# Per-slot completion semaphores for the split-weight stores to DRAM in the head phase

A Trainium2 kernel in raw Bass, reviewed for correctness before it was run.

## The reference

~~~python
import numpy as np
import jax
import jax.numpy as jnp
def _softmax(x, axis=-1):
    return jax.nn.softmax(x, axis=axis)
def _gelu(x):
    return jax.nn.gelu(x, approximate=True)
def _silu(x):
    return jax.nn.silu(x)
def _sigmoid(x):
    return jax.nn.sigmoid(x)
def _layernorm(x, axis=-1, eps=1e-05):
    m = jnp.mean(x, axis=axis, keepdims=True)
    v = jnp.var(x, axis=axis, keepdims=True)
    return (x - m) / jnp.sqrt(v + eps)
def _scatter_add(tgt, idx, src, axis=0):
    return tgt.at[idx].add(src)
def _segment_sum(src, seg, n):
    return jax.ops.segment_sum(src, seg, n)
kernel_name = 'mk_xattn_ffn_d1_seqx_r4_ae9dfa'
def setup_inputs(seed: int=0):
    np.random.seed(seed)
    _w = jnp.asarray
    def _rec_inputs():
        import jax
        import jax.numpy as jnp
        _rk = jax.random.key(seed)
        x = -0.0002928 + 1 * jax.random.normal(jax.random.fold_in(_rk, 1), (1, 2048, 256), jnp.float32)
        _lenS = 2048 - jax.random.randint(jax.random.fold_in(_rk, 7), (1,), 0, max(1, 2048 // 4) + 1, jnp.int32)
        _lenS2 = 1601 - jax.random.randint(jax.random.fold_in(_rk, 8), (1,), 0, max(1, 1601 // 4) + 1, jnp.int32)
        _ctx_768P = jax.random.normal(jax.random.fold_in(_rk, 11), (1, 16, 192), jnp.float32)
        _ctx_768c = jax.random.dirichlet(jax.random.fold_in(_rk, 511), 0.3 * jnp.ones((16,), jnp.float32), (1, 1601))
        _ctx_768t = jnp.einsum('bsk,bkd->bsd', _ctx_768c, _ctx_768P)
        _ctx_768t = _ctx_768t * jax.lax.rsqrt(jnp.mean(jnp.square(_ctx_768t)) + 1e-12) * 0.953939
        ctx_768 = 2.09791e-05 + 1.00001 * (_ctx_768t + 0.3 * jax.random.normal(jax.random.fold_in(_rk, 611), (1, 1601, 192), jnp.float32))
        _validS = jnp.arange(2048)[None, :] < _lenS[:, None]
        _validS2 = jnp.arange(1601)[None, :] < _lenS2[:, None]
        _causal = jnp.tril(jnp.ones((2048, 2048), dtype=bool))
        mask_BxS2_bf1 = jnp.ones((1, 1601), dtype=bool)
        return (x, ctx_768, mask_BxS2_bf1)
    x, ctx_768, mask_BxS2_bf1 = _rec_inputs()
    def _L0_xattn_setup():
        import jax, jax.numpy as jnp
        import numpy as np
        import math
        B, N, M = (4, 256, 256)
        DIM, CTX_DIM = (256, 192)
        HEADS, DIM_HEAD = (16, 64)
        INNER = HEADS * DIM_HEAD
        def layer_norm(t, g, eps=1e-05):
            mean = jnp.mean(t, axis=-1, keepdims=True)
            var = jnp.mean((t - mean) ** 2, axis=-1, keepdims=True)
            return (t - mean) * jax.lax.rsqrt(var + eps) * g
        key = jax.random.key(seed)
        ks = jax.random.split(key, 8)
        return {'x': jax.random.normal(ks[0], (B, N, DIM), jnp.float32), 'context': jax.random.normal(ks[1], (B, M, CTX_DIM), jnp.float32), 'mask': jnp.ones((B, M), dtype=bool), 'g_norm': jnp.ones((DIM,), jnp.float32), 'null_kv': jax.random.normal(ks[2], (2, DIM_HEAD), jnp.float32), 'Wq': jax.random.normal(ks[3], (DIM, INNER), jnp.float32) * DIM ** (-0.5), 'Wkv': jax.random.normal(ks[4], (CTX_DIM, 2 * INNER), jnp.float32) * CTX_DIM ** (-0.5), 'Wout': jax.random.normal(ks[5], (INNER, DIM), jnp.float32) * INNER ** (-0.5), 'g_out': jnp.ones((DIM,), jnp.float32)}
    _L0_xattn_all = _L0_xattn_setup()
    _L0_xattn_in = {k: v for k, v in _L0_xattn_all.items() if k in ('g_norm', 'null_kv', 'Wq', 'Wkv', 'Wout', 'g_out')}
    del _L0_xattn_all
    def _L0_ffn_setup():
        import jax, jax.numpy as jnp
        import numpy as np
        import math
        D_IN = 256
        FEATURES = (1024, 1024, 256)
        BATCH, SEQ = (8, 512)
        def _conn_dense(kernel_bool, x):
            w = jnp.where(kernel_bool, jnp.float32(1.0), jnp.float32(-1.0))
            return x @ w
        key = jax.random.key(seed)
        kx, kk0, kk1, kk2 = jax.random.split(key, 4)
        x = jax.random.normal(kx, (BATCH, SEQ, D_IN), dtype=jnp.float32)
        k0 = jax.random.randint(kk0, (2 * D_IN, FEATURES[0]), 0, 2).astype(jnp.bool_)
        k1 = jax.random.randint(kk1, (FEATURES[0], FEATURES[1]), 0, 2).astype(jnp.bool_)
        k2 = jax.random.randint(kk2, (FEATURES[1], FEATURES[2]), 0, 2).astype(jnp.bool_)
        s0 = jnp.asarray(1.0 / math.sqrt(2 * D_IN), dtype=jnp.float32)
        s1 = jnp.asarray(1.0 / math.sqrt(FEATURES[0]), dtype=jnp.float32)
        s2 = jnp.asarray(1.0 / math.sqrt(FEATURES[1]), dtype=jnp.float32)
        return {'x': x, 'k0': k0, 'k1': k1, 'k2': k2, 's0': s0, 's1': s1, 's2': s2}
    _L0_ffn_all = _L0_ffn_setup()
    _L0_ffn_in = {k: v for k, v in _L0_ffn_all.items() if k in ('k0', 'k1', 'k2', 's0', 's1', 's2')}
    del _L0_ffn_all
    return {'x': x, 'ctx_768': ctx_768, 'mask_BxS2_bf1': mask_BxS2_bf1, 'L0_xattn_g_norm': _L0_xattn_in['g_norm'], 'L0_xattn_null_kv': _L0_xattn_in['null_kv'], 'L0_xattn_Wq': _L0_xattn_in['Wq'], 'L0_xattn_Wkv': _L0_xattn_in['Wkv'], 'L0_xattn_Wout': _L0_xattn_in['Wout'], 'L0_xattn_g_out': _L0_xattn_in['g_out'], 'L0_ffn_k0': _L0_ffn_in['k0'], 'L0_ffn_k1': _L0_ffn_in['k1'], 'L0_ffn_k2': _L0_ffn_in['k2'], 'L0_ffn_s0': _L0_ffn_in['s0'], 'L0_ffn_s1': _L0_ffn_in['s1'], 'L0_ffn_s2': _L0_ffn_in['s2']}
def reference(x, ctx_768, mask_BxS2_bf1, L0_xattn_g_norm, L0_xattn_null_kv, L0_xattn_Wq, L0_xattn_Wkv, L0_xattn_Wout, L0_xattn_g_out, L0_ffn_k0, L0_ffn_k1, L0_ffn_k2, L0_ffn_s0, L0_ffn_s1, L0_ffn_s2):
    import jax
    import jax.numpy as jnp
    def _L0_xattn_ref(x, context, mask, g_norm, null_kv, Wq, Wkv, Wout, g_out):
        import jax, jax.numpy as jnp
        import numpy as np
        import math
        B, N, M = (4, 256, 256)
        DIM, CTX_DIM = (256, 192)
        HEADS, DIM_HEAD = (16, 64)
        INNER = HEADS * DIM_HEAD
        def layer_norm(t, g, eps=1e-05):
            mean = jnp.mean(t, axis=-1, keepdims=True)
            var = jnp.mean((t - mean) ** 2, axis=-1, keepdims=True)
            return (t - mean) * jax.lax.rsqrt(var + eps) * g
        b = x.shape[0]
        scale = DIM_HEAD ** (-0.5)
        sqrt_scale = math.sqrt(scale)
        x = layer_norm(x, g_norm)
        q = x @ Wq
        kv = context @ Wkv
        k, v = jnp.split(kv, 2, axis=-1)
        def to_heads(t):
            return t.reshape(b, t.shape[1], HEADS, DIM_HEAD).transpose(0, 2, 1, 3)
        q, k, v = (to_heads(q), to_heads(k), to_heads(v))
        nk = jnp.broadcast_to(null_kv[0], (b, HEADS, 1, DIM_HEAD))
        nv = jnp.broadcast_to(null_kv[1], (b, HEADS, 1, DIM_HEAD))
        k = jnp.concatenate([nk, k], axis=2)
        v = jnp.concatenate([nv, v], axis=2)
        q = q * sqrt_scale
        k = k * sqrt_scale
        sim = jnp.einsum('bhid,bhjd->bhij', q, k)
        max_neg = -jnp.finfo(sim.dtype).max
        full_mask = jnp.pad(mask, ((0, 0), (1, 0)), constant_values=True)
        sim = jnp.where(full_mask[:, None, None, :], sim, max_neg)
        attn = jax.nn.softmax(sim.astype(jnp.float32), axis=-1).astype(sim.dtype)
        out = jnp.einsum('bhij,bhjd->bhid', attn, v)
        out = out.transpose(0, 2, 1, 3).reshape(b, -1, INNER)
        out = out @ Wout
        return layer_norm(out, g_out)
    def _L0_ffn_ref(x, k0, k1, k2, s0, s1, s2):
        import jax, jax.numpy as jnp
        import numpy as np
        import math
        D_IN = 256
        FEATURES = (1024, 1024, 256)
        BATCH, SEQ = (8, 512)
        def _conn_dense(kernel_bool, x):
            w = jnp.where(kernel_bool, jnp.float32(1.0), jnp.float32(-1.0))
            return x @ w
        h = jnp.concatenate([x, -x], axis=-1)
        h = s0 * _conn_dense(k0, h)
        h = jax.nn.relu(h) * 2
        h = s1 * _conn_dense(k1, h)
        h = jax.nn.relu(h) * 2
        h = s2 * _conn_dense(k2, h)
        return h
    x = x + _L0_xattn_ref(_layernorm(x, axis=-1), ctx_768, mask_BxS2_bf1, L0_xattn_g_norm, L0_xattn_null_kv, L0_xattn_Wq, L0_xattn_Wkv, L0_xattn_Wout, L0_xattn_g_out)
    x = x + _L0_ffn_ref(_layernorm(x, axis=-1), L0_ffn_k0, L0_ffn_k1, L0_ffn_k2, L0_ffn_s0, L0_ffn_s1, L0_ffn_s2)
    return x
_drawn_inputs = setup_inputs
def setup_inputs(seed=0):
    import zlib
    import numpy as np
    out = dict(_drawn_inputs(seed))
    spreads = {'L0_xattn_g_norm': (1.0, 0.2), 'L0_xattn_g_out': (1.0, 0.2)}
    factors = {'L0_xattn_null_kv': 8.0}
    for name, (base, spread) in spreads.items():
        noise = np.random.default_rng([zlib.crc32(name.encode()), seed]).standard_normal(out[name].shape)
        drawn = base * np.exp(spread * noise) if base else spread * noise
        out[name] = jnp.asarray(drawn.astype(out[name].dtype))
    for name, factor in factors.items():
        out[name] = (out[name] * factor).astype(out[name].dtype)
    return out
~~~

## The kernel before

This version failed with a semaphore race:

~~~text
SemaphoreRace: Pool (I-964) waits for semaphore $119 w_stored >= 32, which can be met by SP (I-214) (incremented it to 16), SP (I-215) (incremented it to 32) and also by SP (I-219) (incremented it to 48), SP (I-220) (incremented it to 64): on hardware the wait may pass after either.
~~~

Parts that the change does not touch are left out, as marked.

~~~python
from contextlib import ExitStack
from itertools import islice
import concourse.bass as bass
from concourse import mybir
F32 = mybir.dt.float32
F32R = mybir.dt.float32r
U8 = mybir.dt.uint8
ALU = mybir.AluOpType
ACT = mybir.ActivationFunctionType
AX = mybir.AxisListType
P = 128
SEQ, DIM = 2048, 256
CTX, CDIM = 1601, 192
HEADS, HD = 16, 64
INNER = HEADS * HD
PAIRS = HEADS // 2
QT = SEQ // P
QB, QW = 4, 512
DC = DIM // P
KEYS = CTX + 1
KT = (KEYS + P - 1) // P
KPAD = KT * P
NULL_TILE, NULL_ROW = CTX // P, CTX % P
CAUG = CDIM + 2
C1 = CAUG - P
KCH = KPAD // 4
MXW = 512
MXF = KEYS // MXW
MXR = KEYS - MXF * MXW
MXJ = 4 * MXF + 1
QH = QT // 2
SW = QW // 2
FF = 1024
FK = FF // P
EPS = 1e-5
SCALE = float(HD) ** -0.5
MASKED = -30000.0
STEPS = QB * KT
CYCLES = STEPS // 2
RING = 8
S_BUFS = 2
BY_VECTOR = {QB * PAIRS - 1: (5, 6, 7, 8)}
BY_TENSOR = {b: (12,) for b in range(QB * PAIRS - QB, QB * PAIRS - 1)} | {QB * PAIRS - 1: (11, 12)}
assert STEPS % 2 == 0 and (STEPS - RING // 2) % RING == 0
assert MXF == 3 and 0 < MXR and MXR % 2 == 0 and 4 * MXR <= 512 and KPAD % 4 == 0
CT_N = (KT + 1) // 2
XT_N = QT // 2
V_FIRST = 12
HEAD_BESIDE_Q = 9
V_CUT = 6 * P
PARTS = {0: [("T1", 0), ("T3", 0)], 1: [("W", 0)], 2: [("W", 1)], 3: [("T1", 1), ("T3", 1)]}
K_AT, Q_AT, MX_AT, L_AT, C_AT = (4, 5, 6, 10), (11, 14, 18, 19), (21, 3, 8, 16), (9, 15, 22, 2), (17, 18)
RECIP_AT = (11, 17, 24, 4)
HEAD_SA = 10
REST_AT = {0: 9, 1: 12, 2: 9, 3: 8}
W1_AT = {17: (0, 1, 2), 18: (3, 4, 5), 21: (6,), 22: (7,)}
W0_AT = {17: (0, 1), 18: (2, 3)}
ONE_SUM = QB * PAIRS - 2
ALL_BY_VECTOR = CYCLES * (PAIRS - 1) + 18
# ... lines 60 to 100 left out
PLAN_FIRST, X_FIRST, Y_FIRST, THIRD_FIRST = plan_pair(True, False)
PLAN, X_PAIR, Y_PAIR, THIRD_PAIR = plan_pair(False, False)
PLAN_LAST, X_LAST, Y_LAST, _ = plan_pair(False, True)
# ... lines 104 to 134 left out
HEAD, HEAD_X, HEAD_Y = plan_head()
# ... lines 136 to 171 left out
ROOT, ORDER = plan_chain()
CHAIN_N = len(ORDER)
# ... lines 174 to 177 left out
def xattn_ffn_kernel(nc, x, ctx_in, mask, g_norm, null_kv, wq, wkv, wout, g_out, k0, k1, k2, s0, s1, s2, out):
    wh_dram = nc.dram_tensor("wh_scratch", [PAIRS, P, 4, P], F32, kind="Internal").ap()
    wl_dram = nc.dram_tensor("wl_scratch", [PAIRS, P, 4, P], F32, kind="Internal").ap()
    v_dram = nc.dram_tensor("v_scratch", [PAIRS, P, KT, P], F32, kind="Internal").ap()
    o_dram = nc.dram_tensor("o_scratch", [PAIRS, P, SEQ], F32, kind="Internal").ap()
    s_dram = nc.dram_tensor("s_scratch", [PAIRS, QB, 2, QW], F32, kind="Internal").ap()
    m_dram = nc.dram_tensor("m_scratch", [PAIRS, QB, 2, QW], F32, kind="Internal").ap()
    r_dram = nc.dram_tensor("r_scratch", [PAIRS, QB, 2, QW], F32, kind="Internal").ap()
    with ExitStack() as es:
        def psum(name, shape):
            return es.enter_context(nc.psum_tensor(name, shape, F32))
        def sem(name):
            return es.enter_context(nc.semaphore(name))
# ... lines 191 to 266 left out
        nk, nkl = sb("nk", [1, P], region="head"), sb("nkl", [1, P], F32R, region="head")
        at["wrest"] = at["head"]
        wraw = sb("wraw", [P, 4, INNER], region="head")
        wrest = sb("wrest", [P, 4, INNER], F32R, region="wrest")
        assert at["head"] <= end_head
        k0raw = sb("k0raw", [P, 2 * DC, FF], U8, region="spent")
# ... lines 273 to 277 left out
        hf = [sb(f"hf{r}", [P, QW], region="spent") for r in range(2)]
        assert at["spent"] <= end_tail0, (at["spent"], end_tail0)
        xres = sb("xres", [P, QT, DIM], region="tail0")
        w0 = sb("w0", [P, DC, FF], F32R, region="tail0")
        w1 = [sb("w1_0", [P, FF], F32R, region="tail0")]
        cst = [sb(f"cst{r}", [P, 2, 6], region="tail0") for r in range(2)]
        cmv = [sb(f"cmv{r}", [P, 2, 2], region="tail0") for r in range(2)]
        cve = [sb(f"cve{r}", [P, 2], region="tail0") for r in range(2)]
        crs = [sb(f"crs{r}", [P, 2], region="tail0") for r in range(2)]
        assert at["tail0"] <= end_spent, (at["tail0"], end_spent)
        at["late"] = end_all
        attn = [sb(f"attn{r}", [P, DIM], region="spent") for r in range(2)]
        assert at["spent"] <= end_tail0, (at["spent"], end_tail0)
        at["odd"] = end_all + (FK - 2) * FF * 4
        w1 += [sb(f"w1_{k}", [P, FF], F32R, region="late") for k in range(1, FK)]
        otb = sb("otb", [P, PAIRS, QW], region="late")
        acc_d = sb("acc_d", [P, 2, QW], region="sum")
        fT = [sb(f"fT{m}", [P, QW], region="shift") for m in range(DC)]
        at["parts"] = end_all
        chi0, clo0, c1 = [sb(name, [P, KPAD], F32R, region="parts") for name in ("chi0", "clo0", "c1")]
        wst = [sb(f"wst{r}", [P, 4, P], F32R, region="parts") for r in range(2)]
        nkh = sb("nkh", [1, P], F32R, region="parts")
        assert at["parts"] <= at["odd"]
        at["xhi"] = at["odd"] + FF * 4
        xhi = sb("xhi", [P, DC, SEQ], F32R, region="xhi")
        assert at["xhi"] <= at["late"]
        at["wlo1"] = at["odd"]
        whi = [sb(f"whi{r}", [P, INNER], F32R, region="whi") for r in range(2)]
        wlo = [sb(f"wlo{r}", [P, INNER], F32R, region=f"wlo{r}") for r in range(2)]
        acc_odd = sb("acc_odd", [P, 2, QW], region="odd")
        assert at["late"] <= nc.sbuf_usable_end, (at["late"], nc.sbuf_usable_end)
        yhi = sb("yhi", [P, DC, QW], F32R, region="tail1")
        ylo = sb("ylo", [P, DC, QW], F32R, region="tail1")
        h0hi = sb("h0hi", [P, FK, QW], F32R, region="tail1")
        assert at["tail1"] <= end_early
        h0lo = sb("h0lo", [P, FK, QW], F32R, region="tail1")
        assert at["tail1"] <= end_early + 3 * 2 * QW * 4
        h1hi = sb("h1hi", [P, FK, QW], F32R, region="tail1")
        h1lo = sb("h1lo", [P, FK, QW], F32R, region="tail1")
        w2 = sb("w2", [P, FK, DIM], F32R, region="tail1")
        assert at["tail1"] <= end_all, (at["tail1"], end_all)
        ysb = [sb(f"ysb{r}", [P, DIM], region="raw") for r in range(2)]
        obuf = [sb(f"obuf{r}", [P, 2, DIM], region="raw") for r in range(2)]
        y0 = sb("y0", [P, 4, DIM], region="vp0")
        y0st = sb("y0st", [P, 4, 6], region="vp0")
        y0mv = [sb(f"y0mv{r}", [P, 4, 2], region="vp0") for r in range(2)]
        y0var = [sb(f"y0var{r}", [P, 4], region="vp0") for r in range(2)]
        y0nm = [sb(f"y0nm{r}", [P, 4], region="vp0") for r in range(2)]
        y0rs = [sb(f"y0rs{r}", [P, 4], region="vp0") for r in range(2)]
        ps_s = [psum(f"ps_s{r}", [P, 2, 512]) for r in range(S_BUFS)]
        ps_ox = psum("ps_ox", [P, 4, 512])
        ps_o = [ps_ox[:, 3 * r, :] for r in range(2)]
        ps_x = ps_ox[:, 1:3, :]
        ps_m = [ps_ox[:, 2 * r:2 * r + 2, :] for r in range(2)]
        ps_tr = ps_c = [ps_s[0][:, g, :] for g in range(2)]
        ps_v = [ps_s[1][:, g, :] for g in range(2)]
        ps_t = ps_o
        ps_f = [ps_x[:, 0, :], ps_x[:, 1, :], ps_s[1][:, 0, :]]
        ps_last = ps_s[1][:, 1, :]
        ld_ctx = [sem(f"ld_ctx{c}") for c in range(3)]
        ld_mask, ld_x, ld_g = sem("ld_mask"), [sem(f"ld_x{c}") for c in range(4)], sem("ld_g")
        ld_wv, ld_null_k = sem("ld_wv"), sem("ld_null_k")
        init = sem("init")
        v_hi, v_lo, v_null, v_rest = sem("v_hi"), sem("v_lo"), sem("v_null"), sem("v_rest")
        vp0_filled = sem("vp0_filled")
        ld_wraw, w_split, w_stored, x_hi, c1n_made = sem("ld_wraw"), sem("w_split"), sem("w_stored"), sem("x_hi"), sem("c1n_made")
        ld_nk, nk_split, ld_nulls = sem("ld_nk"), sem("nk_split"), sem("ld_nulls")
        ld_gn, gT_made, gcol_made = sem("ld_gn"), sem("gT_made"), sem("gcol_made")
        ident_made = sem("ident_made")
        clear_ctx = sem("clear_ctx")
        null_set = sem("null_set")
        maskf_made, maskT_made, m13_made, keybias_made = sem("maskf_made"), sem("maskT_made"), sem("m13_made"), sem("keybias_made")
        flag_made = sem("flag_made")
        ctx_masked = sem("ctx_masked")
        tr_made, tr_free = sem("tr_made"), sem("tr_free")
        vh_made, vh_free = sem("vh_made"), sem("vh_free")
        v_stored = [sem(f"v_stored{r}") for r in range(2)]
        ln_stats, ln_var, ln_sd, ln_rs, ln_out = sem("ln_stats"), sem("ln_var"), sem("ln_sd"), sem("ln_rs"), sem("ln_out")
        x_made, x_free, x_half_free = sem("x_made"), sem("x_free"), sem("x_half_free")
        y_job_made, y_job_free = sem("y_job_made"), sem("y_job_free")
        w_loaded = [sem(f"w_loaded{u}") for u in range(2)]
        v_loaded = [sem(f"v_loaded{u}") for u in range(2)]
        k_hi, k_lo, q_hi, q_lo = sem("k_hi"), sem("k_lo"), sem("q_hi"), sem("q_lo")
        shift_stored, shift_set = sem("shift_stored"), [sem(f"shift_set{qb}") for qb in range(QB)]
        seeded_v, seeded_a = sem("seeded_v"), sem("seeded_a")
        mx_made, row_made = sem("mx_made"), sem("row_made")
        s_made = sem("s_made")
        p_made = sem("p_made")
        pv_done = sem("pv_done")
        sums_p, sums_d = sem("sums_p"), sem("sums_d")
        o_copied = sem("o_copied")
        s_copied, s_stored, s_loaded = sem("s_copied"), sem("s_stored"), sem("s_loaded")
        rec_made, r_stored, r_loaded = sem("rec_made"), sem("r_stored"), sem("r_loaded")
        norm_done = sem("norm_done")
        o_stored = [sem(f"o_stored{r}") for r in range(2)]
        ld_raw, ld_wo, ld_gout, ld_res, ot_loaded = sem("ld_raw"), sem("ld_wo"), sem("ld_gout"), sem("ld_res"), sem("ot_loaded")
        s2_made, w0_made, w1_made, w2_made = sem("s2_made"), sem("w0_made"), sem("w1_made"), sem("w2_made")
        y0_stats, y0_var, y0_root, y0_scaled = sem("y0_stats"), sem("y0_var"), sem("y0_root"), sem("y0_scaled")
        y0_step = sem("y0_step")
        c_made, c_free = sem("c_made"), sem("c_free")
        t_made, t_free = sem("t_made"), sem("t_free")
        f_made, f_free = sem("f_made"), sem("f_free")
        h_made, h_free = sem("h_made"), sem("h_free")
        split_step = sem("split_step")
        cv_made, cve_made, crs_made = sem("cv_made"), sem("cve_made"), sem("crs_made")
        cstep = sem("cstep")
        stood = sem("stood")
        y_made, yhi_made, y_split = sem("y_made"), sem("yhi_made"), sem("y_split")
        fT_made = sem("fT_made")
        res_made = sem("res_made")
        out_stored = [sem(f"out_stored{r}") for r in range(2)]
        block = es.enter_context(nc.Block())
        def is_first(pair):
            return isinstance(pair[0], int) and pair[0] == 0
        def x_count(j, pair):
            if pair is None:
                return j
            return X_PAIR * pair[0] + HEAD_X + j
        def post_bank(c, plan):
            return ps_x if plan[c]["third"] is None else ps_m[third_bank(c)]
        def head_x(j):
            return ps_s[0] if j >= HEAD_BESIDE_Q and j % 2 == 0 else ps_x
        def y_count(j, pair):
            if pair is None:
                return j
            if is_first(pair):
                return HEAD_Y + j
            return Y_PAIR * pair[0] + (HEAD_Y + Y_FIRST - Y_PAIR) + j
        def y_bank(c, j, pair):
            return ps_o[j % 2] if pair is None else ps_o[spare_bank(c)[0]]
        def slot(u, s):
            return (STEPS * u + s) % RING
        FIRST_PAIR, LAST_PAIR = (0, 0, 0), (PAIRS - 1, (PAIRS - 1) // 2, (PAIRS - 1) % 2)
        def after(pair):
            if pair is None:
                return FIRST_PAIR
            n, half, u = pair
            return n + 1, half + u, 1 - u
        def pair_loop(eng, body):
            body(FIRST_PAIR, PLAN_FIRST, True, False)
            for n in range(1, PAIRS - 1):
                body((n, n // 2, n % 2), PLAN, False, False)
            body(LAST_PAIR, PLAN_LAST, False, True)
        def turns_before(b):
            return 0 if isinstance(b, int) and b == 0 else 8 * b - 4
        def blocks(n, qb):
            return QB * n + qb
        def load_pair_weights(eng, n, u):
            eng.dma_start(whp[:, :, :].bitcast(F32), wh_dram[n]).then_inc(w_loaded[u], 16)
            eng.dma_start(wlp[:, :, :].bitcast(F32), wl_dram[n, :, 0:3, :]).then_inc(w_loaded[u], 16)
            eng.dma_start(wln[0:CDIM - P, :].bitcast(F32), wl_dram[n, 0:CDIM - P, 3, :]).then_inc(w_loaded[u], 16)
        @block.sync
        def _(sp):
            half = NULL_TILE // 2
            for h in range(2):
                tiles = slice(h * half, (h + 1) * half)
                sp.dma_start(ctxA[:, tiles, 0:CDIM], ctx_in[0, h * half * P:(h + 1) * half * P, :].rearrange("(t p) c -> p t c", p=P)).then_inc(ld_ctx[h], 16)
            sp.wait_ge(clear_ctx, 2)
            sp.dma_start(mask8[0:NULL_TILE, :], mask[0, 0:NULL_TILE * P].rearrange("(t p) -> t p", p=P)).then_inc(ld_mask, 16)
            sp.dma_start(mask8[NULL_TILE:KT, 0:NULL_ROW], mask[:, NULL_TILE * P:CTX]).then_inc(ld_mask, 16)
            sp.dma_start(ctxA[0:NULL_ROW, NULL_TILE, 0:CDIM], ctx_in[0, NULL_TILE * P:CTX, :]).then_inc(ld_ctx[2], 16)
            sp.dma_start(grow[:, :], g_norm.rearrange("(c p) -> c p", p=P)).then_inc(ld_gn, 16)
            def load_x(c):
                sp.dma_start(xs[:, 4 * c:4 * c + 4, :], x[0, c * QW:(c + 1) * QW, :].rearrange("(t p) d -> p t d", p=P)).then_inc(ld_x[c], 16)
            load_x(0)
            sp.wait_ge(init, 4)
            row = CDIM - P
            sp.dma_start(wkp1[row:row + 1, :].rearrange("a (h d) -> a h d", h=2),
                         null_kv[0:1, :].unsqueeze(1).broadcast_to([1, 2, HD])).then_inc(ld_null_k, 16)
            sp.dma_start(wkp0[:, :], wkv[0:P, 0:P]).then_inc(w_loaded[0], 16)
            sp.dma_start(wkp1[0:CDIM - P, :], wkv[P:CDIM, 0:P]).then_inc(w_loaded[0], 16)
            sp.dma_start(wraw[:, 0:DC, :], wq[:, :].rearrange("(c p) n -> p c n", p=P)).then_inc(w_loaded[0], 16)
            load_x(1)
            sp.dma_start(wv0[:, :], wkv[0:P, INNER:2 * INNER]).then_inc(ld_wv, 16)
            for r in range(2):
                sp.dma_start(wv1[rows(r), :], wkv[P:CDIM, INNER:2 * INNER]).then_inc(ld_wv, 16)
            load_x(2)
            load_x(3)
            sp.dma_start(wraw[:, 2, :], wkv[0:P, 0:INNER]).then_inc(ld_wraw, 16)
            for r in range(2):
                sp.dma_start(wraw[rows(r), 3, :], wkv[P:CDIM, 0:INNER]).then_inc(ld_wraw, 16)
            sp.dma_start(nk[:, :].rearrange("a (h d) -> a h d", h=2),
                         null_kv[0:1, :].unsqueeze(1).broadcast_to([1, 2, HD])).then_inc(ld_nk, 16)
            for c, s in enumerate((s0, s1, s2)):
                sp.dma_start(scol[:, c:c + 1], s.unsqueeze(0).broadcast_to([P, 1])).then_inc(ld_g, 16)
            def store_weights(n):
                sp.wait_ge(w_split, 2 * n + 2)
                sp.dma_start(wh_dram[n], wst[n % 2][:, :, :].bitcast(F32)).then_inc(w_stored, 16)
                sp.dma_start(wl_dram[n], wrest[:, :, n * P:(n + 1) * P].bitcast(F32)).then_inc(w_stored, 16)
            def store_v(kt):
                sp.wait_ge(vh_free, 2 * (kt + 1))
                keys = slice(0, NULL_ROW if kt == NULL_TILE else P)
                sp.dma_start(v_dram[:, keys, kt, :].rearrange("r p d -> p r d"),
                             vsb[kt % 2][keys, :].rearrange("p (r d) -> p r d", d=P)).then_inc(v_stored[kt % 2], 16)
                if kt < PAIRS - 1:
                    store_weights(kt + 1)
                if kt == NULL_TILE:
                    sp.dma_start(v_dram[:, NULL_ROW + 1:P, kt, :].rearrange("r p d -> p r d"),
                                 vsb[kt % 2][NULL_ROW + 1:P, :].rearrange("p (r d) -> p r d", d=P)).then_inc(v_rest, 16)
            def store_shift(n, qb):
                b = blocks(n, qb)
                sp.wait_ge(row_made, b + 1)
                sp.dma_start(m_dram[n, qb].rearrange("g (t w) -> (g t) w", w=P), rowbuf[qb % 2][:, :]).then_inc(shift_stored, 16)
            def spread_shift(n, qb):
                b = blocks(n, qb)
                sp.wait_ge(shift_stored, 16 * (b + 1))
                if b >= 2:
                    by_vector, by_scalar = seeds_until(KT * (b - 1) - 1)
                    sp.wait_ge(seeded_v, by_vector)
                    sp.wait_ge(seeded_a, by_scalar)
                sp.dma_start(shift[qb % 2][:, :, :], m_dram[n, qb].unsqueeze(0).broadcast_to([P, 2, QW])).then_inc(shift_set[qb], 16)
            def set_shift(n, qb):
                store_shift(n, qb)
                spread_shift(n, qb)
            def store_sums(n, qb):
                b = blocks(n, qb)
                sp.wait_ge(s_copied, b + 1)
                for g in range(2):
                    sp.dma_start(s_dram[n, qb, g].rearrange("(h w) -> h w", w=SW), s_sb[g * HD:g * HD + HD:32, :]).then_inc(s_stored, 16)
            def spread_sums(n, qb):
                b = blocks(n, qb)
                sp.wait_ge(s_stored, 32 * (b + 1))
                sp.dma_start(s8[:, :], s_dram[n, qb].rearrange("g (p w) -> (g p) w", w=8)).then_inc(s_loaded, 16)
            def store_rec(n, qb):
                b = blocks(n, qb)
                sp.wait_ge(rec_made, b + 1)
                sp.dma_start(r_dram[n, qb].rearrange("g (p w) -> (g p) w", w=8), r8[:, :]).then_inc(r_stored, 16)
            def spread_rec(n, qb):
                b = blocks(n, qb)
                sp.wait_ge(r_stored, 16 * (b + 1))
                for g in range(2):
                    sp.dma_start(rb[rows(g), :], r_dram[n, qb, g, :].unsqueeze(0).broadcast_to([HD, QW])).then_inc(r_loaded, 16)
            def store_o(n, qb):
                sp.wait_ge(norm_done, blocks(n, qb) + 1)
                sp.dma_start(o_dram[n, :, qb * QW:(qb + 1) * QW], o_sb[qb % 2][:, :]).then_inc(o_stored[qb % 2], 16)
            for g in range(2):
                sp.dma_start(v_dram[:, NULL_ROW, NULL_TILE, rows(g)],
                             null_kv[1:2, :].broadcast_to([PAIRS, HD])).then_inc(v_null, 16)
            sp.wait_ge(nk_split, 2)
            sp.dma_start(wln[row:row + 1, :].bitcast(F32), nkh[:, :].bitcast(F32)).then_inc(ld_nulls, 16)
            sp.dma_start(wln[row + 1:row + 2, :].bitcast(F32), nkl[:, :].bitcast(F32)).then_inc(ld_nulls, 16)
            stores = 1
            for _, job in HEAD:
                if job[0] == "V" and job[1] % 2 and job[2]:
                    store_v(job[1] // 2)
                    stores += 1
                    if stores == 1:
                        spread_shift(0, 0)
                elif job[0] == "MX":
                    store_shift(0, 0)
                    stores = 0
            sp.wait_ge(vp0_filled, KT)
            sp.dma_start(vp[0][NULL_ROW:NULL_ROW + 1, NULL_TILE, :].rearrange("a (h d) -> a h d", h=2),
                         null_kv[1:2, :].unsqueeze(1).broadcast_to([1, 2, HD])).then_inc(v_loaded[0], 16)
            for r in range(2):
                sp.wait_ge(v_stored[r], 16 * ((KT + 1 - r) // 2))
            sp.wait_ge(v_rest, 16)
            sp.wait_ge(v_null, 32)
            sp.wait_ge(w_stored, 32 * (PAIRS - 1))
            def load_ot(b):
                sp.dma_start(otb[:, :, :], o_dram[:, :, bass.ds(b * QW, QW)].rearrange("k p q -> p k q")).then_inc(ot_loaded, 16)
            def body(pair, plan, first, last):
                n, half, u = pair
                nn, nhalf, nu = after(pair)
                if not last:
                    sp.wait_ge(q_lo, QB * (n + 1))
                    sp.wait_ge(k_lo, 4 * (n + 1))
                    load_pair_weights(sp, nn, nu)
                if not first:
                    store_o(n - 1, 2)
                    sp.wait_ge(pv_done, RING + STEPS * n)
                if not last:
                    sp.dma_start(vp[nu][:, :, :], v_dram[nn]).then_inc(v_loaded[nu], 16)
                if not first:
                    store_sums(n - 1, 3)
                    spread_sums(n - 1, 3)
                set_shift(n, 1)
                if not first:
                    store_rec(n - 1, 3)
                    spread_rec(n - 1, 3)
                    store_o(n - 1, 3)
                store_sums(n, 0)
                spread_sums(n, 0)
                set_shift(n, 2)
                store_rec(n, 0)
                spread_rec(n, 0)
                store_o(n, 0)
                if last:
                    sp.wait_ge(o_stored[0], 16 * (2 * PAIRS - 1))
                    load_ot(0)
                store_sums(n, 1)
                spread_sums(n, 1)
                set_shift(n, 3)
                store_rec(n, 1)
                spread_rec(n, 1)
                store_o(n, 1)
                if last:
                    sp.wait_ge(y0_var, 2)
                    sp.wait_ge(o_stored[1], 16 * (2 * PAIRS - 1))
                    load_ot(1)
                store_sums(n, 2)
                spread_sums(n, 2)
                if not last:
                    set_shift(nn, 0)
                store_rec(n, 2)
                spread_rec(n, 2)
                if last:
                    store_o(n, 2)
                    store_sums(n, 3)
                    spread_sums(n, 3)
                    store_rec(n, 3)
                    spread_rec(n, 3)
                    store_o(n, 3)
            pair_loop(sp, body)
            def store_out(b):
                for h in range(2):
                    sp.wait_ge(res_made, 4 * b + 2 * h + 2)
                    sp.dma_start(out[0, bass.ds(b * QW + h * 2 * P, 2 * P), :].rearrange("(t p) d -> p t d", p=P),
                                 obuf[h][:, :, :]).then_inc(out_stored[h], 16)
            for r in range(2):
                sp.wait_ge(o_stored[r], 16 * 2 * PAIRS)
            for b in range(QB - 2):
                sp.wait_ge(c_made, 4 * b + 4)
                load_ot(b + 2)
# ... lines 602 to 607 left out
        def _(gp):
# ... lines 609 to 622 left out
            gp.memset(minus_one[:, :], -1.0)
            gp.memset(minus_half[:, :], -0.5)
            gp.memset(eps2col[:, :], EPS * EPS).then_inc(init, 1)
            gp.memset(null_ind[:, :], 0.0).then_inc(null_set, 1)
            gp.wait_ge(null_set, 1)
            gp.affine_select(out=null_ind[:, NULL_TILE:KT], in_=null_ind[:, NULL_TILE:KT],
                             compare_op=ALU.not_equal, fill=1.0, base=-NULL_ROW, pattern=[[0, 1]],
                             channel_multiplier=1).then_inc(null_set, 1)
            gp.memset(mx[:, :, :], 0.0).then_inc(init, 1)
            def add(n, u, qb, k):
                b = blocks(n, qb)
                chain, tiles = adds_of(b)[k]
                sum_to = acc_odd[:, :, :] if chain else acc[qb % 2][:, :, :]
                terms = [prob[:, slot(u, KT * qb + kt), :, :] for kt in tiles]
                if tiles:
                    gp.wait_ge(p_made, S_BUFS + STEPS * n + KT * qb + tiles[-1] + 1)
                if len(terms) < 2:
                    terms.insert(0, sum_to)
                if len(terms) < 2:
                    terms.append(acc_odd[:, :, :])
                one_behind = b >= ONE_SUM or not tiles
                if sums_until(b) + k - 1 + one_behind > 0:
                    gp.wait_ge(sums_p, sums_until(b) + k - 1 + one_behind)
                gp.tensor_tensor(sum_to, terms[0], terms[1], ALU.add).then_inc(sums_p, 1)
            def normalise_o(n, qb):
                b = blocks(n, qb)
                gp.wait_ge(r_loaded, 32 * (b + 1))
                gp.wait_ge(o_copied, b + 1)
                gp.tensor_tensor(o_sb[qb % 2][:, :], o_sb[qb % 2][:, :], rb[:, :], ALU.mult).then_inc(norm_done, 1)
            def root_of_block_0(r):
                gp.wait_ge(y0_var, 2 + r)
                gp.tensor_scalar(y0var[r][:, :], y0mv[r][:, :, 1], EPS, None, ALU.add).then_inc(y0_root, 1)
                gp.tensor_scalar(y0nm[r][:, :], y0mv[r][:, :, 0], -1.0, None, ALU.mult).then_inc(y0_root, 1)
                gp.wait_ge(y0_root, 4 * r + 1)
                gp.tensor_tensor(y0rs[r][:, :], y0var[r][:, :], minus_half[:, :], ALU.pow).then_inc(y0_root, 1)
                gp.wait_ge(y0_root, 4 * r + 3)
                gp.tensor_tensor(y0nm[r][:, :], y0nm[r][:, :], y0rs[r][:, :], ALU.mult).then_inc(y0_root, 1)
            def body(pair, plan, first, last):
                n, half, u = pair
                for qb in range(QB):
                    adds = adds_of(blocks(n, qb))
                    for k in range(len(adds)):
                        if last and qb == 2 and 11 in adds[k][1]:
                            root_of_block_0(0)
                        if last and qb == 3 and 9 in adds[k][1]:
                            root_of_block_0(1)
                        add(n, u, qb, k)
                        if qb == 0 and k == 0 and not first:
                            normalise_o(n - 1, 2)
                    if qb == 0 and not first:
                        normalise_o(n - 1, 3)
                    if qb:
                        if qb < 3:
                            normalise_o(n, qb - 1)
            def split_weights(n):
                cols = slice(n * P, (n + 1) * P)
                if n == 0:
                    gp.wait_ge(w_loaded[0], 48)
                    gp.tensor_copy(whp[:, 0:DC, :], wraw[:, 0:DC, cols]).then_inc(w_split, 1)
                    gp.wait_ge(w_split, 1)
                    gp.tensor_tensor(wlp[:, 0:DC, :], wraw[:, 0:DC, cols], whp[:, 0:DC, :].bitcast(F32), ALU.subtract).then_inc(w_split, 1)
                    return
                if n == 1:
                    gp.wait_ge(ld_wraw, 48)
                if n >= 3:
                    gp.wait_ge(w_stored, 32 * (n - 2))
                gp.tensor_copy(wst[n % 2][:, :, :], wraw[:, :, cols]).then_inc(w_split, 1)
                gp.wait_ge(w_split, 2 * n + 1)
                gp.tensor_tensor(wrest[:, :, cols], wraw[:, :, cols], wst[n % 2][:, :, :].bitcast(F32), ALU.subtract).then_inc(w_split, 1)
            gp.sem_inc(sums_p, 1)
            gp.wait_ge(init, 6)
            split_weights(0)
            gp.wait_ge(ld_nk, 16)
            gp.tensor_copy(nkh[:, :], nk[:, :]).then_inc(nk_split, 1)
            gp.wait_ge(nk_split, 1)
            gp.tensor_tensor(nkl[:, :], nk[:, :], nkh[:, :].bitcast(F32), ALU.subtract).then_inc(nk_split, 1)
            for kt in range(KT):
                if kt < PAIRS - 1:
                    split_weights(kt + 1)
                gp.wait_ge(vh_free, 2 * kt + 1)
                gp.tensor_copy(vp[0][:, kt, :], vsb[kt % 2][:, 0:P]).then_inc(vp0_filled, 1)
            pair_loop(gp, body)
            def root(i, r, n):
                gp.wait_ge(cv_made, n + 1)
                gp.tensor_tensor(cve[i % 2][:, r:r + 1], cmv[i % 2][:, r, 1:2], epscol[:, :], ALU.add).then_inc(cve_made, 1)
                gp.wait_ge(cve_made, n + 1)
                gp.tensor_tensor(crs[i % 2][:, r:r + 1], cve[i % 2][:, r:r + 1], minus_half[:, 0:1], ALU.pow).then_inc(crs_made, 1)
            def roots(b):
                for k in range(5):
                    if k < 4:
                        root(k, 0, 8 * (b - 1) + ROOT[("A", k)])
                    if k >= 1:
                        root(k - 1, 1, 8 * (b - 1) + ROOT[("B", k - 1)])
            for b in range(QB - 1):
                roots(b + 1)
        @block.scalar
        def _(act):
            act.sem_inc(p_made, S_BUFS)
            act.sem_inc(f_free, 3)
            def spare(c, j, job, pair):
                at = y_count(j, pair)
                ps = y_bank(c, j, pair)
                if job[0] in "KQ":
                    nxt, _, nu = after(pair)
                    act.wait_ge(y_job_made, at + 1)
                    if job[0] == "K":
                        cols = slice(job[2] * KCH, (job[2] + 1) * KCH)
                        act.activation(kh[nu][:, cols], ps[:, 0:KCH], ACT.Copy).then_inc(k_hi, 1)
                    else:
                        cols = slice(job[2] * QW, (job[2] + 1) * QW)
                        act.activation(qh[nu][:, cols], ps[:, :], ACT.Copy).then_inc(q_hi, 1)
                elif job[0] == "MX":
                    _, dn, qb = job
                    n = 0 if pair is None else pair[0] + dn
                    b = blocks(n, qb)
                    act.wait_ge(y_job_made, at + 1)
                    if b >= 2:
                        act.wait_ge(shift_stored, 16 * (b - 1))
                    act.activation(rowbuf[qb % 2][:, :], ps[0:8, 0:P], ACT.Copy, scale=-1.0).then_inc(row_made, 1)
                    act.wait_ge(row_made, b + 1)
                    act.sem_inc(y_job_free, 1)
                else:
                    _, dn, qb = job
                    b = blocks(pair[0] + dn, qb)
                    act.wait_ge(y_job_made, at + 1)
                    if not (is_first(pair) and b == 0):
                        act.wait_ge(s_stored, 32 * b)
                    act.activation(s_sb[:, :], ps[:, 0:SW], ACT.Copy).then_inc(s_copied, 1)
                    act.wait_ge(s_copied, b + 1)
                    act.sem_inc(y_job_free, 1)
            def copy_o(n, qb, first):
# ... lines 754 to 784 left out
            for n, job in HEAD:
# ... lines 786 to 796 left out
                elif job[0] == "XT":
# ... lines 798 to 800 left out
                    for c in range(DC):
                        act.activation(xhi[:, c, t * P:(t + 2) * P], ps_tr[i % 2][:, c * 2 * P:(c + 1) * 2 * P],
                                       ACT.Copy, scale=gcol[:, c:c + 1]).then_inc(x_hi, 1)
                elif job[0] == "V":
                    if job[2]:
# ... lines 806 to 808 left out
                        if job[1] == 6:
                            act.wait_ge(v_lo, 6)
                            act.activation(c1n[:, :], cT1[:, :], ACT.Copy).then_inc(c1n_made, 1)
                elif job[0] != "SA":
                    spare(0, n, ("MX", 0, 0) if job[0] == "MX" else (job[0], 0, job[1]), None)
# ... lines 814 to 949 left out
        def _(dve):
# ... lines 951 to 1060 left out
            def rest_of_x(k):
                cols = slice(2 * k * P, 2 * (k + 1) * P)
                for c in range(DC):
                    dve.wait_ge(x_hi, DC * k + c + 1)
                    rest = dve.scalar_tensor_tensor(xlo[:, c, cols], ps_tr[(CT_N + k) % 2][:, c * 2 * P:(c + 1) * 2 * P], gcol[:, c:c + 1],
                                                    xhi[:, c, cols].bitcast(F32), ALU.mult, ALU.subtract)
# ... lines 1067 to 1254 left out
        def _(pe):
# ... lines 1256 to 1305 left out
            def spare(c, j, job, pair, plan=None):
# ... lines 1307 to 1323 left out
                if job[0] == "K":
# ... lines 1325 to 1336 left out
                    else:
                        if i == 0:
                            pe.wait_ge(c1n_made, 1)
                            pe.wait_ge(ld_nulls, 32)
                        pe.matmul(ps[:, 0:KCH], whp[:, 2, :], chi0[:, cols], start=True, stop=False)
# ... lines 1342 to 1346 left out
                elif job[0] == "Q":
                    i = job[2]
                    if pair is None:
                        pe.wait_ge(w_split, 2)
                        pe.wait_ge(tr_free, CT_N + 2 * i + 2)
                    cols = slice(i * QW, (i + 1) * QW)
# ... lines 1353 to 1566 left out
_INS = ["x", "ctx_768", "mask_BxS2_bf1", "L0_xattn_g_norm", "L0_xattn_null_kv", "L0_xattn_Wq", "L0_xattn_Wkv",
        "L0_xattn_Wout", "L0_xattn_g_out", "L0_ffn_k0", "L0_ffn_k1", "L0_ffn_k2", "L0_ffn_s0", "L0_ffn_s1", "L0_ffn_s2"]
def kernel(**inputs):
# ... lines 1570 to 1574 left out
    for name in _INS:
# ... lines 1576 to 1579 left out
        args.append(nc.dram_tensor(f"in_{name}", a.shape, mybir.dt.from_np(a.dtype), kind="ExternalInput").ap())
    out = nc.dram_tensor("out", (1, SEQ, DIM), F32, kind="ExternalOutput").ap()
# ... lines 1582 to 1585 left out
~~~

## The change

During the head, Pool splits each later pair's Q and K weights into a rounded part in `wst[n % 2]` and a remainder left in place in `wrest`, and SP stores both to `wh_dram` and `wl_dram` for reloading pair by pair. The change replaces the single `w_stored` semaphore by one per staging buffer, indexed by `n % 2`. Pool's wait before refilling a `wst` buffer then counts only the stores of that buffer. SP waits for both totals before the pair loop reads the scratch tensors.

~~~diff
--- before.py
+++ after.py
@@ -339,9 +339,10 @@
         ld_wv, ld_null_k = sem("ld_wv"), sem("ld_null_k")
         init = sem("init")
         v_hi, v_lo, v_null, v_rest = sem("v_hi"), sem("v_lo"), sem("v_null"), sem("v_rest")
         vp0_filled = sem("vp0_filled")
-        ld_wraw, w_split, w_stored, x_hi, c1n_made = sem("ld_wraw"), sem("w_split"), sem("w_stored"), sem("x_hi"), sem("c1n_made")
+        ld_wraw, w_split, x_hi, c1n_made = sem("ld_wraw"), sem("w_split"), sem("x_hi"), sem("c1n_made")
+        w_stored = [sem(f"w_stored{r}") for r in range(2)]
         ld_nk, nk_split, ld_nulls = sem("ld_nk"), sem("nk_split"), sem("ld_nulls")
         ld_gn, gT_made, gcol_made = sem("ld_gn"), sem("gT_made"), sem("gcol_made")
         ident_made = sem("ident_made")
         clear_ctx = sem("clear_ctx")
@@ -461,10 +462,10 @@
             for c, s in enumerate((s0, s1, s2)):
                 sp.dma_start(scol[:, c:c + 1], s.unsqueeze(0).broadcast_to([P, 1])).then_inc(ld_g, 16)
             def store_weights(n):
                 sp.wait_ge(w_split, 2 * n + 2)
-                sp.dma_start(wh_dram[n], wst[n % 2][:, :, :].bitcast(F32)).then_inc(w_stored, 16)
-                sp.dma_start(wl_dram[n], wrest[:, :, n * P:(n + 1) * P].bitcast(F32)).then_inc(w_stored, 16)
+                sp.dma_start(wh_dram[n], wst[n % 2][:, :, :].bitcast(F32)).then_inc(w_stored[n % 2], 16)
+                sp.dma_start(wl_dram[n], wrest[:, :, n * P:(n + 1) * P].bitcast(F32)).then_inc(w_stored[n % 2], 16)
             def store_v(kt):
                 sp.wait_ge(vh_free, 2 * (kt + 1))
                 keys = slice(0, NULL_ROW if kt == NULL_TILE else P)
                 sp.dma_start(v_dram[:, keys, kt, :].rearrange("r p d -> p r d"),
@@ -532,9 +533,10 @@
             for r in range(2):
                 sp.wait_ge(v_stored[r], 16 * ((KT + 1 - r) // 2))
             sp.wait_ge(v_rest, 16)
             sp.wait_ge(v_null, 32)
-            sp.wait_ge(w_stored, 32 * (PAIRS - 1))
+            for r in range(2):
+                sp.wait_ge(w_stored[r], 32 * ((PAIRS - 1 + r) // 2))
             def load_ot(b):
                 sp.dma_start(otb[:, :, :], o_dram[:, :, bass.ds(b * QW, QW)].rearrange("k p q -> p k q")).then_inc(ot_loaded, 16)
             def body(pair, plan, first, last):
                 n, half, u = pair
@@ -684,9 +686,9 @@
                     return
                 if n == 1:
                     gp.wait_ge(ld_wraw, 48)
                 if n >= 3:
-                    gp.wait_ge(w_stored, 32 * (n - 2))
+                    gp.wait_ge(w_stored[n % 2], 32 * ((n - 1) // 2))
                 gp.tensor_copy(wst[n % 2][:, :, :], wraw[:, :, cols]).then_inc(w_split, 1)
                 gp.wait_ge(w_split, 2 * n + 1)
                 gp.tensor_tensor(wrest[:, :, cols], wraw[:, :, cols], wst[n % 2][:, :, :].bitcast(F32), ALU.subtract).then_inc(w_split, 1)
             gp.sem_inc(sums_p, 1)
~~~

## The check

The check is the build for the chip, then a run in the instruction-level simulator with its race detector on. The run must end, and the outputs must be finite and agree with the reference within bounds. The ways it can end:

A. it passes
B. a data race: two accesses to the same memory (SBUF, PSUM or DRAM) that nothing orders, a PSUM bank conflict among them
C. a semaphore race: a wait that different increments can meet, or an increment or clear that is not ordered with a wait and can change what the wait sees
D. deadlock or hang: instructions wait on each other for ever, whether the build finds the cycle, the simulator stops, or the run times out
E. NaN or inf turns up in an output or on the way
F. wrong values: finite, but they differ from the reference by more than the check allows
G. a read of memory that was never written or still holds another tile's data, or an access out of bounds
H. the build refuses the kernel: no space, an operand or instruction that the hardware rules do not allow, or a check of the builder such as low-precision accumulation
I. the chip stops the program with an error

## The review, before the run

**What the change must cure.** Store pairs 1 and 2 could be in flight together on one semaphore, so `w_stored >= 32` could be met by 16 from each. The Trainium skill's page "DMA: Bandwidth & Descriptors" describes this hazard and asks for one semaphore per in-flight slot.

**Counts, with PAIRS = 8.** `store_weights(kt + 1)` runs for `kt < PAIRS - 1`, so n = 1..7.
- `w_stored[1]` receives n = 1, 3, 5, 7, 32 each, to 128.
- `w_stored[0]` receives n = 2, 4, 6, to 96.
- SP's final wait `32 * ((PAIRS - 1 + r) // 2)` gives 96 for r = 0 and 128 for r = 1. Both are exact.
- Pool's wait `32 * ((n - 1) // 2)` on `w_stored[n % 2]`:
  - n = 3 needs 32 (store 1) and n = 4 needs 32 (store 2).
  - n = 5 needs 64 (stores 1, 3) and n = 6 needs 64 (stores 2, 4).
  - n = 7 needs 96 (stores 1, 3, 5).
  - Each includes store n-2, the last reader of the same `wst` buffer.

**Can a later store meet an earlier wait?** Store n needs `sp.wait_ge(w_split, 2 * n + 2)`. Pool raises `w_split` that far only after its own wait for n. Store 3 therefore cannot start before Pool has passed `w_stored[1] >= 32`, and the same holds for 5, 6 and 7. The two DMAs of one store share a semaphore, but every wait is a multiple of 32 and needs both.

**Deadlock.** Split 3 (kt = 2) waits for store 1, which needs `vh_free >= 2` and split 1. Split 4 waits for store 2, which needs `vh_free >= 4`. Neither depends on a later Pool step. The prefixes waited for are no longer than before.

**Buffers.**
- `wrest` starts where `wraw` starts, and the subtraction reads and writes the same columns in one instruction. Column block 0 is only read.
- `wl_dram` and `wh_dram` are read after both final waits.
- `whp`, `wlp` and `wln` are refilled after `q_lo >= QB * (n + 1)` and `k_lo >= 4 * (n + 1)`.
- Null rows 64 and 65 of `wln` are disjoint from the reloaded rows 0..63, and PE waits `ld_nulls >= 32`.
- `wst` in "parts" is overlaid by late `w1` tiles. Those are scheduled in the last pair, long after SP's waits feed `w_loaded` and PE.

**Other DMA semaphores, looking for the same pattern.**
- `v_stored` is already per parity; its totals of 112 and 96 match KT = 13.
- `shift_stored`, `s_stored` and `r_stored` are waited on by SP before their next store.
- `s_loaded` is serialised through `rec_made`, and `r_loaded` through `store_o`'s `norm_done` wait.
- `o_stored` is per parity and `shift_set` is per block.
- `ld_wraw`, `ld_nulls` and `v_null` are waited on at their full sums where shown.
- `w_loaded[0]` takes three loads at the start, and Pool waits for 48. PE's own wait is not shown.

**Build.** The change adds one semaphore to about 120. `w_stored` is the 20th in the list and had number 119, so the highest should be near 220, below 256. No tile or shape changes. A hidden use of the old scalar `w_stored` would break the build, but the shown waits look complete.

**Numerics.** No value is altered. The hi/lo split is `copy` to F32R then `subtract` against its F32 view, as for pair 0.

**Least trusted place.** The last stores of `wrest`, n = 6 and 7, are awaited only by SP. Anything laid over the `wrest` columns they read must be ordered after those stores. Buffers for pair 1 are ordered through `w_loaded`; a probability slot written by ScalarE in pair 0 would not be. The layout lines that decide this are not shown. The earlier run stopped at Pool's n = 3 wait, so the rest of the head, the pair loop and the tail have no evidence from that run.

Chances: A 0.64, B 0.11, C 0.09, D 0.04, E 0.01, F 0.06, G 0.02, H 0.02, I 0.01.

Forecast: A

## The result

The version failed with a data race.

~~~text
PsumBankConflict: PSUM bank conflict (core 0): DVE READ(ps_s0) and the earlier Activation READ(ps_s0) both use PSUM bank 1, partitions 0-31, and nothing orders them: the earlier instruction is Activation instruction #37 and engine DVE is only synchronized with Activation instructions through #36. Two engines may not access one 2048-byte PSUM bank within the same 32-partition quadrant at the same time, reads included and whether or not their bytes overlap (here partitions 0-127 on Activation and 0-127 on DVE): the bank is one single-ported RAM per partition and the hardware does not arbitrate. On trn2 the NEFF runs to completion and NRT reports TRAINIUM_NC_ERROR_TYPE_PSUM_COLLISION (NRT_EXEC_COMPLETED_WITH_ERR, code 1004), a colliding read can return corrupted data and a colliding Activation or DVE write is mostly dropped; measured for every pairing of a PE write, an Activation read or write and a DVE read or write in one block, clean across quadrants and across banks. Order the two with a semaphore wait, or put them on different banks. (neuron-cc's scheduler fences such pairs, in a pass concourse does not run; Tile serializes the accesses to each PSUM bank.)
Prior Instruction I-2370 : ACT Activation out=[dt.float32r@xhi_150_set+2048:[[4096, 128], [1, 256]]] in=[dt.float32@ps_s0_set+768:[[1024, 128], [1, 256]], 0, dt.float32@gcol_57_set+1:[[2, 128], [1, 1]], 0] func=ActivationFunctionType.Copy  update:S[x_hi]++1
Current Instruction I-6096 : DVE TensorScalarPtr wait:S[x_hi]>=1 out=[dt.float32r@xlo_81_set:[[4096, 128], [1, 256]]] in=[dt.float32@ps_s0_set+512:[[1024, 128], [1, 256]], dt.float32@gcol_57_set:[[2, 128], [1, 1]], dt.float32@xhi_150_set:[[4096, 128], [1, 256]]] op0=AluOpType.mult reverse0=False op1=AluOpType.subtract reverse1=False apply_transpose=False is_tensor_scalar_addr=False is_scalar_tensor_tensor=True is_tensor_tensor_scan=False negate_second_output=False 
~~~

## The repair

A later version passed the same check. Against the failing version:

~~~diff
--- before.py
+++ after.py
@@ -1056,20 +1056,20 @@
                 for t in range(2 * i, 2 * i + 2):
                     dve.tensor_copy(y0[:, t, :], ps_x[:, t % 2, 0:DIM]).then_inc(y0_step, 1)
                 for t in range(2 * i, 2 * i + 2):
                     got = dve.bn_aggr(y0mv[0][:, t, :], y0st[:, t, :])
                 got.then_inc(y0_var, 1)
                 dve.wait_ge(y0_step, 2 * i + 2)
                 dve.sem_inc(x_free, 1)
             def rest_of_x(k):
                 cols = slice(2 * k * P, 2 * (k + 1) * P)
+                dve.wait_ge(x_hi, DC * (k + 1))
                 for c in range(DC):
-                    dve.wait_ge(x_hi, DC * k + c + 1)
                     rest = dve.scalar_tensor_tensor(xlo[:, c, cols], ps_tr[(CT_N + k) % 2][:, c * 2 * P:(c + 1) * 2 * P], gcol[:, c:c + 1],
                                                     xhi[:, c, cols].bitcast(F32), ALU.mult, ALU.subtract)
                 rest.then_inc(tr_free, 1)
             low_parts = iter(range(1, 7))
             def low_part(what, r):
                 dve.wait_ge(v_hi, next(low_parts))
                 cols = slice(V_CUT, KPAD) if r else slice(0, V_CUT)
                 if what == "W":
                     dve.tensor_tensor(wlo[r][:, :], (wv1 if r else wv0)[:, :], whi[r][:, :].bitcast(F32), ALU.subtract).then_inc(v_lo, 1)
~~~

## Why

The fault lies in the pair of loops that split the transposed, normalised x into a high and a low part. The change did not touch it.

Both loops read one PSUM bank. `ps_tr = ps_c = [ps_s[0][:, g, :] for g in range(2)]` gives two views of 512 fp32, and 512 fp32 fill exactly one 2 KiB bank. Within a view, `c * 2 * P:(c + 1) * 2 * P` with `DC = 2` puts c = 0 in columns 0..255 and c = 1 in columns 256..511. The two halves are disjoint in bytes but share the bank.

ScalarE runs `for c in range(DC)`. It copies one half per trip to `xhi` and ends each trip with `.then_inc(x_hi, 1)`. No printed line stands between the two trips. VectorE's `rest_of_x(k)` waited inside its own loop with `dve.wait_ge(x_hi, DC * k + c + 1)`. For k = 0 and c = 0 that is `x_hi >= 1`, which is met as soon as ScalarE finishes its c = 0 copy. ScalarE can then be in its c = 1 copy while VectorE does its c = 0 subtraction, and both read the same bank.

The message gives the same picture:
- The Activation writes `xhi_150_set+2048`. One c step in `xhi` is SEQ = 2048, so this is c = 1 with t = 0.
- It reads `ps_s0_set+768` = 512 + 256, the second half of `ps_tr[1]`.
- VectorE reads `ps_s0_set+512`, the first half of the same view, behind `wait:S[x_hi]>=1`. CT_N = (13 + 1) // 2 = 7, so `ps_tr[(CT_N + k) % 2]` is `ps_tr[1]` for k = 0.
- "only synchronized with Activation instructions through #36" fits a wait that covers the c = 0 copy, while #37 is the c = 1 copy.

As a data dependency the old wait was sufficient: of `xhi`, VectorE's c-th subtraction reads only the c-th slice. It did not order the bank.

The repair moves the wait in front of the loop as `dve.wait_ge(x_hi, DC * (k + 1))`. For k = 0 this is 2, so both ScalarE copies out of that bank have finished before VectorE's first read. ScalarE adds DC per trip over XT_N = 8 trips, 16 in all, and the last wait is also 16, so the counts match. ScalarE's next trip uses the other view, hence the other bank. When the same view comes round again PE must have refilled it, and `rest.then_inc(tr_free, 1)` still follows VectorE's last read of it. PE's own wait on `tr_free` for these transposes is not printed.

The added wait is the cure, because it creates the missing order. Deleting the per-trip wait only drops one that has become redundant.

The `w_stored` change has nothing to do with this fault. It stands unchanged in the version that passed, so its counts hold. The earlier run had stopped at Pool's wait on `w_stored` and so never reported this conflict.

The loops have the same form for every k, so the other trips had the same gap. The failing run stopped at its first report, so that is not run. Placing the two c halves in different banks would also separate the reads, not run.

## On a chip

The fault would very probably do harm on a chip. The Trainium skill's page "PSUM — Partial Sum Buffer" reports that overlapping ScalarE and VectorE reads of one bank and quadrant, disjoint columns included, raised `PSUM_COLLISION` (status 1004) in all of its runs, and that the readers mostly got wrong data. By the code, VectorE's read is released just as ScalarE moves on to the second half, so overlap is likely, but no chip run of this kernel is shown.

## The review in hindsight

The review closed the `w_stored` counts correctly, and the passing version bears that out. It missed the fault by the range of its search. Under "Other DMA semaphores, looking for the same pattern" it audited only semaphores that DMAs raise, and no line of it examines a PSUM bank. Its "Least trusted place" then went to an SBUF overlay.

It did observe that "the rest of the head, the pair loop and the tail have no evidence from that run". It did not follow that into the printed code that reads PSUM. Three printed pieces were enough to suspect the fault: `ps_tr` as 512-wide views of `ps_s[0]`, the ScalarE loop with `.then_inc(x_hi, 1)` inside it, and VectorE's `dve.wait_ge(x_hi, DC * k + c + 1)`.

Setting c = 0 in the wait shows VectorE released after one of ScalarE's two reads. The slice `c * 2 * P:(c + 1) * 2 * P` shows that the other read is in the same bank. "No value is altered" was true of the change, but it says nothing of the order of the older code's PSUM reads.

## What to carry to other kernels

When two engines walk the same PSUM bank slice by slice, a per-slice handshake can satisfy the data dependency and still leave the bank unordered. Check that the first engine has finished all its accesses to that bank and quadrant before the second begins, and that the second has finished before the first returns to it, reads against reads included. When a change cures the fault that stopped a run, the code which that run never reported on is still unproven, so check every PSUM bank shared by two engines there as well, not only the kind of fault just cured.
